# A change to a kernel

A Trainium2 kernel in Tile. Each change is traced through the code before it is run; then its result is given, and at the end why.

## The inputs

The reference program's inputs, by name, type and shape:

~~~text
x: float32 [2, 2048, 512]
ctx_1024: float32 [2, 77, 512]
mask_BxS2_ff1: float32 [2, 77]
g_xattn: float32 [2]
g_ffn: float32 [2]
L0_xattn_Wq: float32 [512, 512]
L0_xattn_bq: float32 [512]
L0_xattn_Wk: float32 [512, 512]
L0_xattn_bk: float32 [512]
L0_xattn_Wv: float32 [512, 512]
L0_xattn_bv: float32 [512]
L0_xattn_Wo: float32 [512, 512]
L0_xattn_bo: float32 [512]
L0_ffn_rhs: float32 [512, 512]
L1_xattn_Wq: float32 [1024, 512]
L1_xattn_Wk: float32 [1024, 512]
L1_xattn_Wv: float32 [1024, 512]
L1_xattn_Wo: float32 [512, 1024]
L1_xattn_bo: float32 [512]
L1_ffn_prototypes: float32 [32, 512]
L1_ffn_B: float32 [32, 16, 512]
L1_ffn_A: float32 [32, 512, 16]
L1_ffn_bias: float32 [32, 512]
L1_ffn_temp: float32 []
~~~

## The kernel

This version passes the check below. Parts that the changes do not touch are left out, as marked.

~~~python
import math
from contextlib import ExitStack
import numpy as np
import concourse.bacc as bacc
import concourse.bass as bass
import concourse.tile as tile
from concourse import bass_isa, bass_utils, mybir
from concourse._compat import with_exitstack
F16 = mybir.dt.float16
F32 = mybir.dt.float32
I32 = mybir.dt.int32
AF = mybir.ActivationFunctionType
ALU = mybir.AluOpType
AX = mybir.AxisListType
PSUM = bass.MemoryType.PSUM
DRAM = bass.MemoryType.DRAM
P = 128
D = 512
NB = 2
T = 2048
S = 77
H = 16
FL = H * S
NBLK = 10
FLP = NBLK * P
LO = FLP - P
MID = LO + FLP - FL
NT = NB * T // P
TPB = T // P
NE = 32
EPS = 1e-5
MAGIC = 12582912.0
LN15 = 15.0 * math.log(2.0)
BIG = 32768.0
G1 = [(0, 6), (6, 12), (12, 16)]
def blk_heads(b):
    lo = b * P
    hi = min(lo + P, FL) - 1
    return lo // S, hi // S + 1
def blk_rows(b):
    return min(P, FL - b * P)
class Clock:
    HOP = 0.0
    slack, infl = 0.0, 1.0
    SAME = {"PE": 0.0, "DVE": 0.127, "ACT": 0.143, "POOL": 0.096, "DMA": 0.0}
    OTHER = {"PE": 0.2, "DVE": 0.15, "ACT": 0.15, "POOL": 0.09, "DMA": 0.0}
    def __init__(self):
        self.free = {e: [[0.0, 1e9]] for e in ("PE", "DVE", "ACT", "POOL", "PORT")}
        self.acc, self.end, self.prog, self.warm, self.floor, self.dmas = {}, 0.0, [], 3.4, 0.0, []
        self.ops, self.last, self.log = [], [], []
    @staticmethod
    def span(ap):
        d = list(ap.ap)
        size = 2 if ap.dtype == F16 else 4
        off, p0, p1 = ap.offset, 0, 1
        if ap.space != DRAM:
            row, n = d.pop(0)
            p0, off = divmod(off, row)
            p1 = p0 + n
        return ap.tensor.name, off * size, (off + sum((n - 1) * s for s, n in d) + 1) * size, p0, p1
    def busy(self, t):
        return max([a[4] for q in self.acc.get(t.tensor.name, ()) for a in q], default=0.0)
    def when(self, ap):
        n, lo, hi, p0, p1 = self.span(ap)
        return max([a[4] for q in self.acc.get(n, ()) for a in q if lo < a[1] and hi > a[0]], default=0.0)
# ... lines 66 to 79 left out
    def spans(self, me, reads, writes):
        rd, wr = [self.span(v) for v in reads], [self.span(v) for v in writes]
        return rd, [(wr[0][0], 0, 2048, 0, P)] if me == "PE" else wr
    def probe(self, stages, reads, writes):
        eng, cost, port = stages[0]
        t = self.ready(eng, *self.spans(eng, reads, writes))
        return self.fit(self.free, eng, t, cost, port)[1] + cost
# ... lines 87 to 100 left out
    def seek(gaps, t, cost):
        i = len(gaps) - 1
        while i and gaps[i - 1][1] >= t + cost:
            i -= 1
        while max(gaps[i][0], t) + cost > gaps[i][1]:
            i += 1
        return i, max(gaps[i][0], t)
    def fit(self, free, me, t, cost, port):
        while True:
            i, f = self.seek(free[me], t, cost)
            if not port:
                return [(me, i)], f
            j, g = self.seek(free["PORT"], f, cost)
            if g <= f:
                return [(me, i), ("PORT", j)], f
            t = g
    @staticmethod
    def take(gaps, i, first, cost):
        s, e = gaps[i]
        gaps[i : i + 1] = [g for g in ([s, first], [first + cost, e]) if g[1] - g[0] > 0.03]
# ... lines 121 to 167 left out
    def refine(self, rounds):
# ... lines 169 to 171 left out
        for i, (_, deps) in enumerate(self.ops):
# ... lines 173 to 177 left out
        for _ in range(rounds):
# ... lines 179 to 184 left out
        return best
    def add(self, fn, stages, reads, writes, order, alts=None):
        alts = [([(e, c * (1.0 if e == "PE" else self.infl), g) for e, c, g in s], late, f)
                for s, late, f in alts or [(stages, 0.0, fn)]]
# ... lines 189 to 221 left out
def _cols(ap):
    n = 1
    for s in ap.shape[1:]:
        n *= s
    return n
class Engine:
    def __init__(self, e, name, clock):
        self.e, self.name, self.clock = e, name, clock
    def __getattr__(self, op):
        f = getattr(self.e, op)
        def call(*a, **k):
            outs, ins = self.parts(a, k)
            self.clock.add(lambda: f(*a, **k), self.stages(op, outs, ins, ALU.pow in a), ins, outs, self.name)
        return call
    @staticmethod
    def parts(a, k):
        aps = [v for v in a if hasattr(v, "tensor")]
        kws = {n: v for n, v in k.items() if hasattr(v, "tensor")}
        outs = [kws.pop(n) for n in ("out", "accum_out") if n in kws]
        if "out" not in k and aps:
            outs.insert(0, aps.pop(0))
        return outs, aps + list(kws.values())
    def stages(self, op, outs, ins, power=False):
        o = outs[0]
        n = _cols(o)
        if "dma" in op:
            tr = "transpose" in op
            b = n * o.shape[0] * (2 if o.dtype == F16 else 4)
            return [("HWDGE", 0.62 if tr else 0.45, 0.65),
                    ("DMA", 0.875e-3 * n if tr else b / 360e3, 0.95 + self.clock.slack)]
        nm = self.name
        if nm == "PE":
            return [(nm, max((4 if ins[0].dtype == F32 else 1) * n * 0.4167e-3 + 0.0037, 0.027), 0.0)]
        ni = max([n] + [_cols(v) for v in ins])
        ptr = sum(1 for v in ins[1:] if _cols(v) == 1)
        ps = any(v.space == PSUM for v in ins)
        if nm == "ACT":
            return [(nm, 0.095 + ni * 0.833e-3 + 0.093 * (ptr + (len(outs) > 1)) - 0.045 * ps, 0.0)]
        inner = [v for v in ins if v.space != PSUM and _cols(v) > 1]
        if nm == "DVE":
            c, two = 1.04e-3, o.space != PSUM and not ps and n > 1
            fast = op in ("tensor_copy", "tensor_scalar")
# ... lines 264 to 277 left out
def first_of(choices, *a):
    alts = []
    for e, op, late in choices:
        outs, ins = e.parts(a, {})
        st = e.stages(op, outs, ins)
        alts.append((st, late, lambda f=getattr(e.e, op): f(*a)))
    c = e.clock
    best = min(range(len(alts)), key=lambda i: c.probe(alts[i][0], ins, outs) + alts[i][1] * alts[i][0][0][1])
    st, late, fn = alts.pop(best)
    alts.insert(0, (st, late, fn))
    c.add(fn, st, ins, outs, choices[best][0].name, alts)
@with_exitstack
def flamingo(ctx: ExitStack, tc: tile.TileContext, I, out):
    nc = tc.nc
    opt = dict(first=(11, 10, 4, 4, 3),carve=('uuuu', 'utt'),bufs=(11, 12, 4, 5, 4, 2),pol=(9, 0, 0.2, 0, -0.5),pr=(10, 0, 5, 5, 0, 0, 0, 0),keep=5,bias=(1,0.6,1),win=-1,bonus=(0, 0, 0, -2),load='wk0 wv0 wk1_0 wq0 wk1_1 wo0 rhs wv1_1 wq1_1 wq1_0 wv1_0 wo1_0 wo1_1 At Bt',l1=1,res=(0, 1),ref=2,lat=(.05,.1,1),whole=(6,1,1,0,0))
    opt.update(I.get("_opt", {}))
    ck = Clock()
    ck.HOP, ck.slack, ck.infl = opt.get("lat", (0.18, 0.0, 1.0))
    V, SC, G, PE, SY = (Engine(e, n, ck) for e, n in (
        (nc.vector, "DVE"), (nc.scalar, "ACT"), (nc.gpsimd, "POOL"), (nc.tensor, "PE"), (nc.sync, "SP")))
    bias_ = opt.get("bias", (0.0, 0.0, 0.0))
    def tt(*a):
        first_of(((V, "tensor_tensor", bias_[0]), (G, "tensor_tensor", 0.0)), *a)
    def cpy(*a):
        first_of(((V, "tensor_copy", bias_[1]), (SC, "copy", 0.0)), *a)
    def zero(t):
        first_of(((V, "memset", bias_[2]), (G, "memset", 0.0)), t, 0.0)
    cp = ctx.enter_context(tc.tile_pool(name="cp", bufs=1))
    pp = ctx.enter_context(tc.tile_pool(name="pp", bufs=1))
    dr = ctx.enter_context(tc.tile_pool(name="dr", bufs=1, space=DRAM))
    psp = ctx.enter_context(tc.tile_pool(name="psp", bufs=1, space=PSUM))
    banks = [psp.tile([P, 512], F32, tag=f"bank{i}", name=f"bank{i}") for i in range(8)]
    dvb = banks.pop()
    def ct(name, shape, dt=F32):
        return cp.tile(shape, dt, tag=name, name=name)
    def mm(but=None):
        t = min((b for b in banks if b is not but), key=ck.busy)
        banks.remove(t)
        banks.append(t)
        return t
    slots = {}
    def slot_pool(tag, shape, dt, n):
        slots[tag] = {"free": [], "shape": shape, "dt": dt, "left": n, "n": 0}
    def acq(tag, keep=0):
        r = slots[tag]
        while r["left"] + len(r["free"]) <= keep:
            yield False
        if r["left"]:
            r["left"] -= 1
            r["n"] += 1
            t = cp.tile(r["shape"], r["dt"], tag=f"{tag}_{r['n']}", name=f"{tag}_{r['n']}")
            if tag == "pp":
                V.memset(t[:, FL:], 0.0)
            return t
        t = min(r["free"], key=ck.when)
        r["free"] = [q for q in r["free"] if q is not t]
        return t
    def rel(tag, t):
        slots[tag]["free"].append(t)
    def carve(t, tags):
        flat = t.rearrange("p a n -> p (a n)")
        o = 0
        for g in tags:
            g = {"u": "u", "E": "E", "p": "pp", "t": "pt"}[g]
            n = {"u": D, "E": FL, "pp": FLP // 2, "pt": FLP // 2}[g]
            v = flat[:, o : o + n]
            o += n
            if g == "pp":
                v = f16v(v)
                V.memset(v[:, FL:], 0.0)
            elif g == "pt":
                v = f16v(v).rearrange("p (a n) -> p a n", n=P)
            rel(g, v)
    def until(*names):
        while not all(sw.get(n) for n in names):
            yield False
    def f16v(t):
        return t.bitcast(F16)
    nx, nu, ne, npp, npt, nw = opt.get("bufs", (10, 17, 4, 4, 6, 4))
    n1 = opt.get("first", (10, 8, 4, 2, 2))
    for tag, shape, dt, n in (("x", [P, D], F32, n1[0]), ("u", [P, D], F32, n1[1]), ("E", [P, FL], F32, n1[2]),
                              ("pp", [P, FLP], F16, n1[3]), ("pt", [P, NBLK, P], F16, n1[4]),
                              ("W", [P, 4, D], F32, nw)):
        slot_pool(tag, shape, dt, n)
    def split(h, l, src, scale):
        SC.activation(h, src, AF.Copy, scale=scale)
        V.scalar_tensor_tensor(l, src, scale, h, ALU.mult, ALU.subtract)
# ... lines 365 to 372 left out
    unmagic = ct("unmagic", [P, 1])
    V.memset(unmagic, -MAGIC)
    mx = ct("mx", [P, 18 + P])
    V.memset(mx, 0.0)
    ipad = pp.tile([P, 320], F16, tag="ipad", name="ipad")
    V.memset(ipad, 0.0)
    G.affine_select(out=ipad[:, 96:224], in_=ipad[:, 96:224], compare_op=ALU.not_equal, fill=1.0,
                    base=0, pattern=[[-1, P]], channel_multiplier=1)
    eye = pp.tile([P, P], F32, tag="eye", name="eye")
    V.tensor_copy(eye, ipad[:, 96:224])
    ctxT = pp.tile([P, 4, NB, S], F32, tag="ctxT", name="ctxT")
    SY.dma_start(out=ctxT, in_=I["ctxT"].rearrange("(k p) b s -> p k b s", p=P))
    cols = ct("cols", [P, 16])
    SY.dma_start(out=cols, in_=I["cols"])
    bq, bk, bv, bo1 = (cols[:, i : i + 4] for i in range(0, 16, 4))
    row = pp.tile([P, D + NB * S + 5], F32, tag="row", name="row")
    mk = row[:, D : D + NB * S].rearrange("p (b s) -> p b s", b=NB)
    gv = row[:, D + NB * S : D + NB * S + 4]
    tmpb = row[:, D + NB * S + 4 :]
    def absmax(c0, src):
        n = len(src.shape) - 1
        V.tensor_reduce(mx[: src.shape[0], c0 : c0 + 1], src, (AX.X, AX.XY, AX.XYZ)[n - 1],
                        ALU.max, apply_absolute_value=True)
    def norm2(c0, src, junk=None):
        n = _cols(src)
        j = None
        if junk is None:
            j = yield from acq("E")
            junk = f16v(j)
        jv = junk[: src.shape[0], :n]
        if len(src.shape) == 3:
            jv = jv.rearrange("p (a b) -> p a b", a=src.shape[1])
        c = mx[: src.shape[0], c0 : c0 + 1]
        SC.activation(jv, src, AF.Square, accum_out=c)
        G.tensor_tensor(c, c, phalf[: src.shape[0], :1], ALU.pow)
        if j is not None:
            rel("E", j)
        yield True
    def gmax(name, c0, c1):
        k = c1 - c0
        am = ct(name, [P, k])
        cb = ct(name + "_r", [8, P])
        ps = mm()
        PE.transpose(ps[:, :P], mx[:, c0 : c0 + P], eye)
        V.tensor_reduce(cb[:k, :1], ps[:k, :P], AX.X, ALU.max)
        V.tensor_copy(cb[:k, 1:], cb[:k, :1].broadcast_to([k, P - 1]))
        ps = mm()
        PE.transpose(ps[:, :k], cb[:k, :], eye[:k, :k])
        V.tensor_scalar(am, ps[:, :k], 1e-15, None, ALU.max)
        return am
    def pow2_of(name, am):
        k = am.shape[-1]
        e = ct(name + "_e", [P, k])
        V.tensor_scalar(e.bitcast(I32), am.bitcast(I32), 0x7F800000, None, ALU.bitwise_and)
        s = ct(name + "_s", [P, k])
        V.reciprocal(s, e)
        V.tensor_scalar(s, s, 8192.0, None, ALU.mult)
        return s
    def bound(name, am, add=None):
        t = ct(name, [P, 1])
        V.tensor_tensor(t, am[:, 1:2], am[:, 2:3], ALU.max)
        V.tensor_scalar(t, t, am[:, 0:1], 64.0, ALU.mult, ALU.mult)
        if add is not None:
            V.tensor_tensor(t, t, add, ALU.add)
        V.tensor_scalar(t, t, 1e-15, None, ALU.max)
        return pow2_of(name + "2", t)
    W = {}
    A = ct("A", [P, 4, 2, FL], F16)
    U = ct("U", [P, NBLK, 2, D], F16)
    BB = ct("BB", [P, 4, 2, D], F16)
    AA = ct("AA", [P, 4, 2, D], F16)
    Bh, Bl, Ah, Al = BB[:, :, 0], BB[:, :, 1], AA[:, :, 0], AA[:, :, 1]
    def w32(t):
        return t.bitcast(F32).rearrange("p (k n) -> p k n", k=4)
# ... lines 447 to 464 left out
            def at(k):
                q = slots[k]
                return 0.0 if q["left"] else min([ck.when(t) for t in q["free"]], default=1e9)
# ... lines 468 to 480 left out
    def early_over():
        while not sw.get("late") or len(slots["Wu"]["free"]) < 2:
            yield False
    def wget(n):
        while n not in W:
            yield False
        return W[n]
    def wrel(n):
        rel(wtag[n], W.pop(n))
    def proj(wt, evac):
        for m2 in range(2):
            ps = mm()
            for m in range(2):
                mo = 2 * m2 + m
                o = ps[:, m * NB * S : (m + 1) * NB * S]
                for k in range(4):
                    PE.matmul(o, wt[:, k, mo * P : (mo + 1) * P], ctxT[:, k].rearrange("p b s -> p (b s)"),
                              start=(k == 0), stop=(k == 3))
            evac(m2, ps)
            yield True
    def evac_bias(dst, bias):
        def f(m2, ps):
            for m in range(2):
                mo = 2 * m2 + m
                SC.activation(dst[:, mo, :], ps[:, m * NB * S : (m + 1) * NB * S], AF.Identity,
                              bias=bias[:, mo : mo + 1])
        return f
    kst = ct("kst", [P, H, S], F16)
    v0 = ct("v0", [P, 2, NBLK, 96], F16)
    v0f = ct("v0f", [P, D], F16)
    wq0h = ct("wq0h", [P, 4, D], F16)
    wq0l = ct("wq0l", [P, 4, D], F16)
    wo0h = ct("wo0h", [P, 4, D], F16)
    wo0l = ct("wo0l", [P, 4, D], F16)
    c0 = ct("c0", [P, 1])
    c1 = ct("c1", [P, 1])
    kf = pp.tile([P, 4, NB * S], F32, tag="kf", name="kf")
    vf = pp.tile([P, 4, NB * S], F32, tag="vf", name="vf")
    kst1_d = dr.tile([P, H, S], F16, tag="kst_d", name="kst_d")
    kb_d = dr.tile([2, H, S], F16, tag="kb_d", name="kb_d")
    v01_d = dr.tile([P, 2 * NBLK * 96], F16, tag="v0_d", name="v0_d")
    v0f1_d = dr.tile([P, D], F16, tag="v0f_d", name="v0f_d")
    A1_d = dr.tile([P, 8, FL], F16, tag="A_d", name="A_d")
    U1_d = dr.tile([4, 2, P, FLP], F16, tag="U_d", name="U_d")
    S_ = {}
    tg = ct("tg", [P, 4])
    cf = ct("cf", [P, 1])
    gb0 = ct("gb0", [P, D])
    anyv = ct("anyv", [P, NB])
    sKb = ct("sKb", [P, NB])
    sBb = ct("sBb", [P, NB])
    def build_k(b, dst):
        t = yield from acq("E")
        hl = f16v(t)[:, : 8 * S].rearrange("p (a g s) -> p a g s", a=2, g=4)
        split(hl[:, 0], hl[:, 1], kf[:, :, b * S : (b + 1) * S], sKb[:, b : b + 1])
        m = kst[96:] if b == 0 else f16v(t)[96:, 8 * S : 8 * S + FL].rearrange("p (h s) -> p h s", s=S)
        cpy(m, mk[96:, b, :].unsqueeze(1).broadcast_to([32, H, S]))
        for i, a in enumerate((0, 1, 0)):
            for j in range(4):
                d = dst[32 * i : 32 * i + 32].rearrange("p (g j) s -> p g j s", j=4)
                SY.dma_start(out=d[:, :, j, :], in_=hl[32 * j : 32 * j + 32, a])
        yield True
        yield from until("bsel", "q")
        ps2 = mm(), mm()
        bl = f16v(t)[:4, 8 * S + FL : 16 * S + FL].rearrange("p (a g s) -> p a g s", a=2, g=4)
        for g2, ps in enumerate(ps2):
            for g in range(2):
                PE.matmul(ps[:4, g * S : (g + 1) * S], bsel[:, 2 * g2 + g, :], kf[:, 2 * g2 + g, b * S : (b + 1) * S],
                          start=True, stop=True)
            gs = slice(2 * g2, 2 * g2 + 2)
            split(bl[:, 0, gs], bl[:, 1, gs], ps[:4, : 2 * S].rearrange("p (g s) -> p g s", g=2), sBb[:4, b : b + 1])
        d = (kb_d if b == 0 else dst[96:98]).rearrange("a (g j) s -> j a g s", j=4)
        for a in range(2):
            SY.dma_start(out=d[:, a], in_=bl[:, a])
        if b == 0:
            SY.dma_start(out=dst[96:98], in_=kb_d)
        else:
            SY.dma_start(out=dst[98:], in_=m[2:])
        rel("E", t)
        yield True
    def prepK():
        w = yield from wget("wk0")
        yield from proj(w, evac_bias(kf, bk))
        wrel("wk0")
        absmax(0, kf)
        yield True
        S_["K"] = pow2_of("sK", gmax("amK", 0, 1))
        yield from until("row")
        V.tensor_scalar(sKb, anyv, S_["K"], None, ALU.mult)
        sw["kf"] = True
        yield from build_k(0, kst)
        sw["k"] = True
# ... lines 573 to 591 left out
    def prepQ():
# ... lines 593 to 603 left out
        V.tensor_scalar(sBb, anyv, c0, 1.0 / (512.0 * BIG), ALU.mult, ALU.mult)
        V.reciprocal(c0, c0)
        V.tensor_scalar(c0, c0, 512.0 * 32.0 ** -0.5, None, ALU.mult)
        sw["c0"] = True
        split(wq0h, wq0l, w, sWq)
        yield True
        wrel("wq0")
        sw["q"] = True
    def build_v(b, v0, v0f):
        for hl in range(2):
            vs = yield from acq("E")
            vbd = f16v(vs)[:, : 4 * 564].rearrange("p (g n) -> p g n", g=4)
            zero(vbd)
            for j in range(4):
                r = slice(32 * j, 32 * j + 32)
                c = slice(128 + j * S, 128 + (j + 1) * S)
                src = vf[r, :, b * S : (b + 1) * S]
                SC.activation(vbd[r, :, c], src, AF.Copy, scale=S_["V"][r, :])
                if hl:
                    V.scalar_tensor_tensor(vbd[r, :, c], src, S_["V"][r, :], vbd[r, :, c],
                                           ALU.mult, ALU.subtract)
            yield True
            for half in range(2):
                ps = mm()
                for q in range(5):
                    k = half * 5 + q
                    h0, h1 = blk_heads(k)
                    o = ps[:, q * 96 : q * 96 + 96]
                    gs = sorted({h // 4 for h in range(h0, h1)})
                    for i, g in enumerate(gs):
                        w0 = 128 + 128 * k - 308 * g
                        st = 96 - 32 * (4 * g - h0)
                        PE.matmul(o, vbd[:, g, w0 : w0 + 128], ipad[:, st : st + 96],
                                  start=(i == 0), stop=(i == len(gs) - 1))
                cpy(v0[:, hl, half * 5 : half * 5 + 5, :],
                        ps[:, :480].rearrange("p (q n) -> p q n", n=96))
                yield True
            rel("E", vs)
        V.memset(v0f, 0.0)
        h0, h1 = blk_heads(0)
        SC.copy(v0f[:, : (h1 - h0) * 32], v0[:, 0, 0, : (h1 - h0) * 32])
    def prepV():
        w = yield from wget("wv0")
        yield from proj(w, evac_bias(vf, bv))
        wrel("wv0")
        absmax(2, vf)
        yield True
        w = yield from wget("wo0")
        yield from norm2(3, w, wo0h.rearrange("p k n -> p (k n)"))
        yield True
        s1 = pow2_of("s1", gmax("am1", 2, 4))
        S_["V"], sWo = s1[:, 0:1], s1[:, 1:2]
        yield from until("row")
        V.tensor_tensor(c1, s1[:, 0:1], sWo, ALU.mult)
        V.reciprocal(c1, c1)
        V.tensor_tensor(c1, c1, tg[:, 0:1], ALU.mult)
        yield from build_v(0, v0, v0f)
        sw["v"] = True
        split(wo0h, wo0l, w, sWo)
        wrel("wo0")
        sw["o"] = True
        yield True
    def prep0b():
        yield from build_k(1, kst1_d)
        vs = yield from acq("E")
        v01 = f16v(vs)[:, : 2 * NBLK * 96].rearrange("p (a k n) -> p a k n", a=2, k=NBLK)
        fs = yield from acq("u")
        v0f1 = f16v(fs)[:, :D]
        yield from build_v(1, v01, v0f1)
        SY.dma_start(out=v01_d, in_=f16v(vs)[:, : 2 * NBLK * 96])
        SY.dma_start(out=v0f1_d, in_=v0f1)
        rel("E", vs)
        rel("u", fs)
        sw["0b"] = True
        yield True
    rsb = ct("rsb", [P, D])
# ... lines 680 to 685 left out
        ps = mm()
        for k in range(4):
            PE.transpose(ps[:, k * P : (k + 1) * P], rmx[:, k * P : (k + 1) * P], eye)
        sc = ct("rsc", [P, 2, 4])
# ... lines 690 to 710 left out
        sw["R"] = True
    c3 = ct("c3", [P, 1])
    c4 = ct("c4", [P, 1])
    def heads_of(kt):
        return kt.rearrange("p (m r s) -> p m r s", m=8, r=2)
    def compact(name):
        return pp.tile([P, 8, S], F32, tag=name, name=name)
    def pairs():
        kt = yield from acq("E")
        zero(kt)
        return kt
    def evac_heads(kt, kc, i):
        def f(m2, ps):
            p4 = ps[:, : 4 * S].rearrange("p (m b s) -> p m b s", m=2, b=2)
            mo = 4 * i + 2 * m2
            for r in range(2):
                rs = slice(64 * r, 64 * r + 64)
                cpy(heads_of(kt)[rs, mo : mo + 2, r, :], p4[rs, :, 0, :])
            cpy(kc[:, mo : mo + 2, :], p4[:, :, 1, :])
        return f
    def norm_heads(c0, c1, kt, kc, junk=None):
        yield from norm2(c0, kt, junk)
        yield from norm2(c1, kc, junk)
        V.tensor_tensor(mx[:, c0 : c0 + 1], mx[:, c0 : c0 + 1], mx[:, c1 : c1 + 1], ALU.max)
    def fold(ps, wof, m, kt, h0, h1):
        for pr in range(h0 // 2, h1 // 2):
            PE.matmul(ps[:, (2 * pr - h0) * S : (2 * pr - h0 + 2) * S], wof(pr)[:, m * P : (m + 1) * P],
                      kt[:, 2 * pr * S : 2 * (pr + 1) * S], start=True, stop=True)
    def prepA():
        yield from wget("wk1_0")
        kt = yield from pairs()
        kc = compact("k1")
        for i in range(2):
            w = yield from wget(f"wk1_{i}")
            yield from proj(w, evac_heads(kt, kc, i))
            wrel(f"wk1_{i}")
        yield from norm_heads(4, 7, kt, kc, A[:, 0].rearrange("p a n -> p (a n)"))
        yield True
        wq1 = []
        for i in range(2):
            w = yield from wget(f"wq1_{i}")
            yield from norm2(5 + i, w, A[:, 1 + i].rearrange("p a n -> p (a n)"))
            wq1.append(w)
            yield True
        sA = bound("sA", gmax("am2", 4, 7))
        S_["A"], S_["k1"] = sA, kc
        V.reciprocal(c3, sA)
        V.tensor_scalar(c3, c3, 2.0 ** -14, None, ALU.mult)
        yield True
        for h0, h1 in G1:
            for ki in range(4):
                ps = mm()
                fold(ps, lambda pr: wq1[pr // 4][:, pr % 4, :], ki, kt, h0, h1)
                split(A[:, ki, 0, h0 * S : h1 * S], A[:, ki, 1, h0 * S : h1 * S], ps[:, : (h1 - h0) * S], sA)
                yield True
        rel("E", kt)
        wrel("wq1_0")
        wrel("wq1_1")
        sw["A"] = True
    def prepU():
        yield from wget("wv1_0")
        kt = yield from pairs()
        kc = compact("v1")
        for i in range(2):
            w = yield from wget(f"wv1_{i}")
            yield from proj(w, evac_heads(kt, kc, i))
            wrel(f"wv1_{i}")
        yield from norm_heads(8, 16, kt, kc)
        absmax(11, bo1)
        yield True
        wo1 = []
        for i in range(2):
            w = yield from wget(f"wo1_{i}")
            yield from norm2(9 + i, w)
            wo1.append(w)
            yield True
        am3 = gmax("am3", 8, 12)
        sU = bound("sU", am3, am3[:, 3:4])
        S_["U"], S_["v1"] = sU, kc
        V.reciprocal(c4, sU)
        V.tensor_scalar(c4, c4, tg[:, 1:2], 2.0 ** -15, ALU.mult, ALU.mult)
        yield True
        yield from early_over()
        for m in range(4):
            hl = []
            for a in range(2):
                t = yield from acq("pp", 1 - a)
                hl.append(t)
            for h0, h1 in G1:
                ps = mm()
                fold(ps, lambda pr: wo1[pr // 4][:, pr % 4, :], m, kt, h0, h1)
                if h0 == 0:
                    V.tensor_scalar(ps[:, :S], ps[:, :S], bo1[:, m : m + 1], None, ALU.add)
                cs = slice(h0 * S, h1 * S)
                split(hl[0][:, cs], hl[1][:, cs], ps[:, : (h1 - h0) * S], sU)
                yield True
            cpy(hl[0][:, FL:], hl[0][:, LO:MID])
            cpy(hl[1][:, FL : 2 * FL - MID], hl[0][:, MID:FL])
            for a in range(2):
                SY.dma_start_transpose(U[:, :, a, m * P : (m + 1) * P], hl[a])
                rel("pp", hl[a])
            yield True
        rel("E", kt)
        wrel("wo1_0")
        wrel("wo1_1")
        sw["U"] = True
    def prep1b():
        kt = yield from pairs()
        for src, kc, sc, bias in ((I["wq1"], S_["k1"], S_["A"], None), (I["wo1T"], S_["v1"], S_["U"], bo1)):
            for r in range(2):
                rs = slice(64 * r, 64 * r + 64)
                cpy(heads_of(kt)[rs, :, r, :], kc[rs])
            yield True
            for pr in range(8):
                w = yield from acq("u")
                SY.dma_start(out=w, in_=src[pr * P : (pr + 1) * P, :])
                yield True
                c2 = slice(2 * pr * S, 2 * (pr + 1) * S)
                st = yield from acq("pp")
                sv = st[:, :FL].rearrange("p (m a n) -> p m a n", m=4, a=2)
                for m2 in range(2):
                    ps = mm()
                    for j in range(2):
                        m = 2 * m2 + j
                        o = ps[:, 2 * j * S : 2 * (j + 1) * S]
                        PE.matmul(o, w[:, m * P : (m + 1) * P], kt[:, c2], start=True, stop=True)
                        if bias is not None and pr == 0:
                            V.tensor_scalar(o[:, :S], o[:, :S], bias[:, m : m + 1], None, ALU.add)
                    ms = slice(2 * m2, 2 * m2 + 2)
                    split(sv[:, ms, 0, :], sv[:, ms, 1, :],
                          ps[:, : 4 * S].rearrange("p (k n) -> p k n", k=2), sc)
                    yield True
                rel("u", w)
                d = A1_d[:, :, c2] if bias is None else U1_d[:, :, :, c2].rearrange("m a p n -> p (m a) n")
                SY.dma_start(out=d, in_=sv.rearrange("p m a n -> p (m a) n"))
                if bias is not None and pr == 7:
                    c = FL - 2 * S
                    for a, t0, s0, s1 in ((0, FL, LO, MID), (1, FL, MID, FL), (1, 2 * FL - MID, MID, MID + FLP + MID - 2 * FL)):
                        SY.dma_start(out=U1_d[:, a, :, t0 : t0 + s1 - s0].rearrange("m p n -> p m n"),
                                     in_=sv[:, :, 0, s0 - c : s1 - c])
                rel("pp", st)
                yield True
        rel("E", kt)
        sw["1b"] = True
    mph = ct("mph", [P, 4, NE], F16)
    mpl = ct("mpl", [P, 4, NE], F16)
# ... lines 857 to 863 left out
    def prepM():
        ms = yield from acq("u")
        mp = ms[:, : 4 * NE].rearrange("p (k n) -> p k n", k=4)
        SY.dma_start(out=mp, in_=I["protoT"].rearrange("(k p) n -> p k n", p=P))
# ... lines 868 to 871 left out
        ones = pp.tile([P, P], F32, tag="ones", name="ones")
# ... lines 873 to 907 left out
        SC.activation(bst, bs, AF.Copy, scale=s4[:96, 3:4])
# ... lines 909 to 911 left out
        ps = mm()
# ... lines 913 to 923 left out
        sw["M"] = True
    x_t, small, ph = {}, {}, {}
    def sml(c, lo, hi):
        n = x_t[c].tensor.name
        if n not in small:
            small[n] = cp.tile([P, 168], F32, tag=f"s_{n}", name=f"s_{n}")
        return small[n][:, lo:hi]
    where_ = {}
    def pst(c, lo, hi):
        n = x_t[c].tensor.name
        i = where_.setdefault(n, len(where_))
        assert i < 12
        return dvb[:, 17 * i + lo : 17 * i + hi]
# ... lines 937 to 953 left out
        hl = yield from acq("u")
# ... lines 955 to 965 left out
    def probs_T(E, pack):
# ... lines 967 to 987 left out
        return PTh, PTl
    def softmax(E3, o, h0, h1, raw, nm, su, scale, shift):
        o3 = o.rearrange("p (h s) -> p h s", s=S)
        V.tensor_reduce(raw[:, h0:h1], o3, AX.X, ALU.max, negate=True)
        V.tensor_scalar(nm[:, h0:h1], raw[:, h0:h1], scale, shift, ALU.mult, ALU.add)
        for h in range(h0, h1):
            SC.activation(E3[:, h, :], o3[:, h - h0, :], AF.Exp, bias=nm[:, h : h + 1],
                          scale=scale, accum_out=su[:, h : h + 1])
    def mm12(ps, xv, wh, wl, stop=True):
        n = 0
        for x0, w_ in ((0, wh), (0, wl), (4, wh)):
            for k in range(4):
                PE.matmul(ps, xv[:, x0 + k, :], w_(k), start=(n == 0), stop=stop and n == 11)
                n += 1
    def L0(c):
# ... lines 1003 to 1011 left out
        ps = mm()
# ... lines 1013 to 1029 left out
        if c == TPB:
            while done["L0"] < TPB or not sw.get("0b"):
                yield False
            SY.dma_start(out=kst, in_=kst1_d)
            SY.dma_start(out=v0.rearrange("p a k n -> p (a k n)"), in_=v01_d)
            SY.dma_start(out=v0f, in_=v0f1_d)
            sw["L0"] = True
        while c > TPB and not sw.get("L0"):
            yield False
        yield from until("k")
        E = yield from acq("E", 0 if sw.get("U") else opt.get("res", (0, 0))[0])
        E3 = E.rearrange("p (h s) -> p h s", s=S)
        raw, nm, su = pst(c, 0, 16), sml(c, 32, 48), sml(c, 48, 64)
        for h0, h1 in G1:
# ... lines 1044 to 1055 left out
        on = yield from acq("u")
        ps = mm()
        n = 0
        for p_, v_ in ((PTh, 0), (PTh, 1), (PTl, 0)):
            for k in range(NBLK):
                h0, h1 = blk_heads(k)
                r = blk_rows(k)
                if n == 0:
                    PE.matmul(ps, p_[:, 0, :], v0f, start=True, stop=False)
                else:
                    PE.matmul(ps[:, h0 * 32 : h1 * 32], p_[:r, k, :],
                              v0[:r, v_, k, : (h1 - h0) * 32], start=False, stop=(n == 3 * NBLK - 1))
                n += 1
        rel("pt", PTh)
        rel("pt", PTl)
# ... lines 1071 to 1077 left out
        ps = mm()
# ... lines 1079 to 1086 left out
        V.tensor_reduce(am, xn, AX.X, ALU.max, apply_absolute_value=True)
# ... lines 1088 to 1091 left out
        SC.activation(xn, xn, AF.Identity, bias=magic, scale=iv)
        yield True
        hl = yield from acq("u")
        h = f16v(hl)[:, :D]
        SC.activation(h, xn, AF.Identity, bias=unmagic)
# ... lines 1097 to 1104 left out
        ps = mm()
# ... lines 1106 to 1112 left out
    def L1(c):
# ... lines 1114 to 1130 left out
        E = yield from acq("E", 0 if sw.get("U") else opt.get("res", (0, 0))[0])
        E3 = E.rearrange("p (h s) -> p h s", s=S)
        raw, nm, su = pst(c, 0, 16), sml(c, 32, 48), sml(c, 48, 64)
        for h0, h1 in G1:
# ... lines 1135 to 1148 left out
        ps = mm()
        banks.pop()
        for i, (p_, u_) in enumerate(((PTh, 0), (PTh, 1), (PTl, 0))):
# ... lines 1152 to 1163 left out
    def M1(c):
# ... lines 1165 to 1175 left out
        ps = mm()
# ... lines 1177 to 1183 left out
        V.max(wp[:, :8], nd)
        dd = sml(c, 12, 14)
        G.tensor_scalar(dd, m8[:, 0:2], -1.0, None, ALU.mult)
        G.tensor_tensor(dd, dd, phalf, ALU.pow)
        V.tensor_copy(top[:, 0:2], wp[:, 0:2])
        t = sml(c, 96, 128)
        V.match_replace(t, top, nd, 1.0)
        yield True
        e = sml(c, 14, 15)
        V.tensor_scalar(e, dd[:, 0:1], dd[:, 1:2], None, ALU.subtract)
        SC.activation(e, e, AF.Exp, scale=rt)
        r = sml(c, 15, 16)
        V.tensor_scalar(r, e, 1.0, None, ALU.add)
        V.reciprocal(r, r)
        V.tensor_scalar(e, e, r, None, ALU.mult)
        w = sml(c, 128, 160)
        V.tensor_scalar(n0, nd, m8[:, 0:1], r, ALU.is_equal, ALU.mult)
        V.tensor_scalar(wp, n0, e, None, ALU.max)
        V.scalar_tensor_tensor(w, t, 0.0, wp, ALU.is_gt, ALU.mult)
        yield True
        hw = yield from acq("u")
        ps = mm()
        mm12(ps, xv, lambda k: Bh[:, k, :], lambda k: Bl[:, k, :])
        rel("u", xT)
# ... lines 1208 to 1216 left out
        ps = mm()
# ... lines 1218 to 1223 left out
        SY.dma_start(out=out[b, r * P : (r + 1) * P, :], in_=xt)
        rel("x", x_t.pop(c))
        yield True
    def chain(c):
        while done["x"] != c:
            yield False
        xt = yield from acq("x")
        done["x"] += 1
        b, r = divmod(c, TPB)
        SY.dma_start(out=xt, in_=I["x"][b, r * P : (r + 1) * P, :])
        x_t[c] = xt
        yield True
        for i, f in enumerate((L0, F0, L1, M1)):
            ph[c] = i
            yield from f(c)
    def grow(dst):
        for i, t_ in enumerate(("x", "u", "E", "pp", "pt")):
            slots[t_]["left"] += dst[i] - size[i]
            size[i] = dst[i]
    def more():
        yield from until("loaded")
        cv = opt.get("carve", ("uuuu", "uuuu", "ppt", "ttt"))
        for i in range(nw):
            t = yield from acq("W")
            carve(t, cv[i])
        yield from until("M", "A", "U")
        grow(opt.get("mid", size))
        yield from until("1b")
        carve(S_["k1"], opt.get("c1", "u"))
        carve(S_["v1"], opt.get("c2", "u"))
        grow((nx, nu, ne, npp, npt))
    def second():
        yield from until("M")
        yield from prep0b()
        yield from prep1b()
    size = list(n1)
    def where(g):
        o = []
        while g is not None:
            o.append(f"{g.__name__}:{g.gi_frame.f_lineno}")
            g = g.gi_yieldfrom
        return o
    nch = opt.get("nch") or NT
    stg, late, age, urge, end = opt.get("pol", (9.0, 0.0, 0.5, 0.0, 0.0))
    pr = opt.get("pr", (0,) * 9)
# ... lines 1269 to 1272 left out
    bonus = opt.get("bonus", (0.0, 0.0, 0.0, 0.0))
    blocked, now, marks, fin = [], 0.0, {}, {}
    steps, win = {}, opt.get("win", 1.0)
    def step(j):
        return (j[2].__name__, j[3])
    def est(j):
        t = j[0] + (j[1] if j[2].__name__ != "chain" else 0.0)
        eng, cost = steps.get(step(j), ("", 0.0))
        for s, e in ck.free.get(eng, ()):
            if max(s, t) + cost <= e:
                return max(s, t)
        return t
    def key(j):
        if j[2].__name__ != "chain":
            return j[0] + j[1]
        return j[0] - bonus[ph.get(j[1], 0)] + (age if len(jobs) + len(blocked) > nx else end) * j[1]
    tab = opt.get("tab")
    span_ = {}
    def ident(j):
        return (j[2].__name__, j[1] if j[2].__name__ == "chain" else 0, j[3])
# ... lines 1293 to 1299 left out
        def prio(e, j):
            if j[2].__name__ != "chain":
                return (-1000.0, e)
            a_ = age if len(jobs) + len(blocked) > nx else end
            return (a_ * j[1] - bonus[ph.get(j[1], 0)], e)
# ... lines 1305 to 1359 left out
    for t, _, fn in sorted(prog, key=lambda q: q[:2]):
# ... lines 1361 to 1363 left out
def build(shapes, nch=None, opt=None):
    nc = bacc.Bacc("TRN2", target_bir_lowering=False, num_devices=1)
    I = {n: nc.dram_tensor(n + "_dram", list(s), F32, kind="ExternalInput").ap() for n, s in shapes.items()}
    I["_opt"] = dict(opt or {}, nch=nch)
    out = nc.dram_tensor("out_0_dram", [NB, T, D], F32, kind="ExternalOutput").ap()
    with tile.TileContext(nc, auto_bufs=True, schedule_with_timeline_sim=True) as tc:
        flamingo(tc, I, out)
    nc.finalize()
    return nc
# ... lines 1373 to 1396 left out
def kernel(**inputs):
    a = lay(inputs)
    nc = build({k: v.shape for k, v in a.items()})
    r = bass_utils.run_bass_kernel_spmd(nc, [{k + "_dram": v for k, v in a.items()}], core_ids=[0])
    return r.results[0]["out_0_dram"]
~~~

## The check

Each version is built for the chip and then run in the instruction-level simulator with its race detector on. The run must end, and the outputs must be finite and agree with the reference within bounds. A version can fail by a data race, a semaphore race, a deadlock, NaN or inf, wrong values, a read of memory that it has not written, or a refusal by the build. The simulator fills memory that was never written with NaN and refuses most reads of bytes that still belong to an earlier tile. Tile gives a tile its slot at its first write; tiles of one tag take their slots in the order in which the code first writes them, while other ready work may be reordered; a deadlock over slots is found when the kernel is built.

## Change 1, to the kernel above

~~~diff
--- before.py
+++ after.py
@@ -251,7 +251,8 @@
                     ("DMA", 0.875e-3 * n if tr else b / 360e3, 0.95 + self.clock.slack)]
         nm = self.name
         if nm == "PE":
-            return [(nm, max((4 if ins[0].dtype == F32 else 1) * n * 0.4167e-3 + 0.0037, 0.027), 0.0)]
+            half = ins[0].dtype == F32 and ins[1].shape[0] == 64
+            return [(nm, max((2 if half else 4 if ins[0].dtype == F32 else 1) * n * 0.4167e-3 + 0.0037, 0.027), 0.0)]
         ni = max([n] + [_cols(v) for v in ins])
         ptr = sum(1 for v in ins[1:] if _cols(v) == 1)
         ps = any(v.space == PSUM for v in ins)
@@ -289,7 +290,7 @@
 @with_exitstack
 def flamingo(ctx: ExitStack, tc: tile.TileContext, I, out):
     nc = tc.nc
-    opt = dict(first=(11, 10, 4, 4, 3),carve=('uuuu', 'utt'),bufs=(11, 12, 4, 5, 4, 2),pol=(9, 0, 0.2, 0, -0.5),pr=(10, 0, 5, 5, 0, 0, 0, 0),keep=5,bias=(1,0.6,1),win=-1,bonus=(0, 0, 0, -2),load='wk0 wv0 wk1_0 wq0 wk1_1 wo0 rhs wv1_1 wq1_1 wq1_0 wv1_0 wo1_0 wo1_1 At Bt',l1=1,res=(0, 1),ref=2,lat=(.05,.1,1),whole=(6,1,1,0,0))
+    opt = dict(first=(11, 10, 3, 4, 3),carve=('uuuu', 'utt'),bufs=(11, 11, 4, 5, 4, 2),pol=(9, 0, 0.2, 0, -0.5),pr=(10, 0, 5, 5, 0, 0, 0, 0),keep=5,bias=(1,0.6,1),win=-1,bonus=(0, 0, 0, -2),load='wk0 wv0 wk1_0 wq0 wk1_1 wo0 rhs wv1_1 wq1_1 wq1_0 wv1_0 wo1_0 wo1_1 At Bt',l1=1,res=(0, 1),ref=2,lat=(.05,.1,1),whole=(6,1,1,0,0))
     opt.update(I.get("_opt", {}))
     ck = Clock()
     ck.HOP, ck.slack, ck.infl = opt.get("lat", (0.18, 0.0, 1.0))
@@ -373,6 +374,7 @@
     unmagic = ct("unmagic", [P, 1])
     V.memset(unmagic, -MAGIC)
     mx = ct("mx", [P, 18 + P])
+    cb = ct("cb", [8, P])
     V.memset(mx, 0.0)
     ipad = pp.tile([P, 320], F16, tag="ipad", name="ipad")
     V.memset(ipad, 0.0)
@@ -411,7 +413,6 @@
     def gmax(name, c0, c1):
         k = c1 - c0
         am = ct(name, [P, k])
-        cb = ct(name + "_r", [8, P])
         ps = mm()
         PE.transpose(ps[:, :P], mx[:, c0 : c0 + P], eye)
         V.tensor_reduce(cb[:k, :1], ps[:k, :P], AX.X, ALU.max)
@@ -507,7 +508,6 @@
         return f
     kst = ct("kst", [P, H, S], F16)
     v0 = ct("v0", [P, 2, NBLK, 96], F16)
-    v0f = ct("v0f", [P, D], F16)
     wq0h = ct("wq0h", [P, 4, D], F16)
     wq0l = ct("wq0l", [P, 4, D], F16)
     wo0h = ct("wo0h", [P, 4, D], F16)
@@ -519,7 +519,6 @@
     kst1_d = dr.tile([P, H, S], F16, tag="kst_d", name="kst_d")
     kb_d = dr.tile([2, H, S], F16, tag="kb_d", name="kb_d")
     v01_d = dr.tile([P, 2 * NBLK * 96], F16, tag="v0_d", name="v0_d")
-    v0f1_d = dr.tile([P, D], F16, tag="v0f_d", name="v0f_d")
     A1_d = dr.tile([P, 8, FL], F16, tag="A_d", name="A_d")
     U1_d = dr.tile([4, 2, P, FLP], F16, tag="U_d", name="U_d")
     S_ = {}
@@ -609,7 +608,7 @@
         yield True
         wrel("wq0")
         sw["q"] = True
-    def build_v(b, v0, v0f):
+    def build_v(b, v0):
         for hl in range(2):
             vs = yield from acq("E")
             vbd = f16v(vs)[:, : 4 * 564].rearrange("p (g n) -> p g n", g=4)
@@ -639,9 +638,6 @@
                         ps[:, :480].rearrange("p (q n) -> p q n", n=96))
                 yield True
             rel("E", vs)
-        V.memset(v0f, 0.0)
-        h0, h1 = blk_heads(0)
-        SC.copy(v0f[:, : (h1 - h0) * 32], v0[:, 0, 0, : (h1 - h0) * 32])
     def prepV():
         w = yield from wget("wv0")
         yield from proj(w, evac_bias(vf, bv))
@@ -657,7 +653,7 @@
         V.tensor_tensor(c1, s1[:, 0:1], sWo, ALU.mult)
         V.reciprocal(c1, c1)
         V.tensor_tensor(c1, c1, tg[:, 0:1], ALU.mult)
-        yield from build_v(0, v0, v0f)
+        yield from build_v(0, v0)
         sw["v"] = True
         split(wo0h, wo0l, w, sWo)
         wrel("wo0")
@@ -667,13 +663,9 @@
         yield from build_k(1, kst1_d)
         vs = yield from acq("E")
         v01 = f16v(vs)[:, : 2 * NBLK * 96].rearrange("p (a k n) -> p a k n", a=2, k=NBLK)
-        fs = yield from acq("u")
-        v0f1 = f16v(fs)[:, :D]
-        yield from build_v(1, v01, v0f1)
+        yield from build_v(1, v01)
         SY.dma_start(out=v01_d, in_=f16v(vs)[:, : 2 * NBLK * 96])
-        SY.dma_start(out=v0f1_d, in_=v0f1)
         rel("E", vs)
-        rel("u", fs)
         sw["0b"] = True
         yield True
     rsb = ct("rsb", [P, D])
@@ -711,40 +703,35 @@
         sw["R"] = True
     c3 = ct("c3", [P, 1])
     c4 = ct("c4", [P, 1])
-    def heads_of(kt):
-        return kt.rearrange("p (m r s) -> p m r s", m=8, r=2)
     def compact(name):
-        return pp.tile([P, 8, S], F32, tag=name, name=name)
-    def pairs():
-        kt = yield from acq("E")
-        zero(kt)
-        return kt
-    def evac_heads(kt, kc, i):
+        return pp.tile([P, NB, 8, S], F32, tag=name, name=name)
+    def evac_heads(kc, i):
         def f(m2, ps):
-            p4 = ps[:, : 4 * S].rearrange("p (m b s) -> p m b s", m=2, b=2)
             mo = 4 * i + 2 * m2
-            for r in range(2):
-                rs = slice(64 * r, 64 * r + 64)
-                cpy(heads_of(kt)[rs, mo : mo + 2, r, :], p4[rs, :, 0, :])
-            cpy(kc[:, mo : mo + 2, :], p4[:, :, 1, :])
+            cpy(kc[:, :, mo : mo + 2, :], ps[:, : 4 * S].rearrange("p (m b s) -> p b m s", m=2, b=2))
         return f
-    def norm_heads(c0, c1, kt, kc, junk=None):
-        yield from norm2(c0, kt, junk)
-        yield from norm2(c1, kc, junk)
-        V.tensor_tensor(mx[:, c0 : c0 + 1], mx[:, c0 : c0 + 1], mx[:, c1 : c1 + 1], ALU.max)
-    def fold(ps, wof, m, kt, h0, h1):
-        for pr in range(h0 // 2, h1 // 2):
-            PE.matmul(ps[:, (2 * pr - h0) * S : (2 * pr - h0 + 2) * S], wof(pr)[:, m * P : (m + 1) * P],
-                      kt[:, 2 * pr * S : 2 * (pr + 1) * S], start=True, stop=True)
+    def fold(wof, kc, b, prs, ms):
+        a = mm()
+        ps2 = a, mm(a)
+        o = 0
+        for m in ms:
+            for pr in prs:
+                for r in range(2):
+                    rs = slice(64 * r, 64 * r + 64)
+                    PE.matmul(ps2[r][:, o : o + S], wof(pr)[rs, m * P : (m + 1) * P], kc[rs, b, pr, :],
+                              start=True, stop=True)
+                o += S
+        return [ps[:, :o] for ps in ps2]
+    def head2(t, pr0, n, r):
+        return t[:, 2 * pr0 * S : 2 * (pr0 + n) * S].rearrange("p (m r s) -> p m r s", m=n, r=2)[:, :, r, :]
     def prepA():
         yield from wget("wk1_0")
-        kt = yield from pairs()
         kc = compact("k1")
         for i in range(2):
             w = yield from wget(f"wk1_{i}")
-            yield from proj(w, evac_heads(kt, kc, i))
+            yield from proj(w, evac_heads(kc, i))
             wrel(f"wk1_{i}")
-        yield from norm_heads(4, 7, kt, kc, A[:, 0].rearrange("p a n -> p (a n)"))
+        yield from norm2(4, kc.rearrange("p b m s -> p (b m s)"), A[:, 0].rearrange("p a n -> p (a n)"))
         yield True
         wq1 = []
         for i in range(2):
@@ -757,25 +744,24 @@
         V.reciprocal(c3, sA)
         V.tensor_scalar(c3, c3, 2.0 ** -14, None, ALU.mult)
         yield True
-        for h0, h1 in G1:
+        for i in range(2):
             for ki in range(4):
-                ps = mm()
-                fold(ps, lambda pr: wq1[pr // 4][:, pr % 4, :], ki, kt, h0, h1)
-                split(A[:, ki, 0, h0 * S : h1 * S], A[:, ki, 1, h0 * S : h1 * S], ps[:, : (h1 - h0) * S], sA)
+                ps2 = fold(lambda pr: wq1[pr // 4][:, pr % 4, :], kc, 0, range(4 * i, 4 * i + 4), (ki,))
+                for r, ps in enumerate(ps2):
+                    split(head2(A[:, ki, 0], 4 * i, 4, r), head2(A[:, ki, 1], 4 * i, 4, r),
+                          ps.rearrange("p (m s) -> p m s", s=S), sA)
                 yield True
-        rel("E", kt)
         wrel("wq1_0")
         wrel("wq1_1")
         sw["A"] = True
     def prepU():
         yield from wget("wv1_0")
-        kt = yield from pairs()
         kc = compact("v1")
         for i in range(2):
             w = yield from wget(f"wv1_{i}")
-            yield from proj(w, evac_heads(kt, kc, i))
+            yield from proj(w, evac_heads(kc, i))
             wrel(f"wv1_{i}")
-        yield from norm_heads(8, 16, kt, kc)
+        yield from norm2(8, kc.rearrange("p b m s -> p (b m s)"))
         absmax(11, bo1)
         yield True
         wo1 = []
@@ -796,13 +782,13 @@
             for a in range(2):
                 t = yield from acq("pp", 1 - a)
                 hl.append(t)
-            for h0, h1 in G1:
-                ps = mm()
-                fold(ps, lambda pr: wo1[pr // 4][:, pr % 4, :], m, kt, h0, h1)
-                if h0 == 0:
-                    V.tensor_scalar(ps[:, :S], ps[:, :S], bo1[:, m : m + 1], None, ALU.add)
-                cs = slice(h0 * S, h1 * S)
-                split(hl[0][:, cs], hl[1][:, cs], ps[:, : (h1 - h0) * S], sU)
+            for i in range(2):
+                ps2 = fold(lambda pr: wo1[pr // 4][:, pr % 4, :], kc, 0, range(4 * i, 4 * i + 4), (m,))
+                if i == 0:
+                    V.tensor_scalar(ps2[0][:, :S], ps2[0][:, :S], bo1[:, m : m + 1], None, ALU.add)
+                for r, ps in enumerate(ps2):
+                    split(head2(hl[0], 4 * i, 4, r), head2(hl[1], 4 * i, 4, r),
+                          ps.rearrange("p (m s) -> p m s", s=S), sU)
                 yield True
             cpy(hl[0][:, FL:], hl[0][:, LO:MID])
             cpy(hl[1][:, FL : 2 * FL - MID], hl[0][:, MID:FL])
@@ -810,17 +796,11 @@
                 SY.dma_start_transpose(U[:, :, a, m * P : (m + 1) * P], hl[a])
                 rel("pp", hl[a])
             yield True
-        rel("E", kt)
         wrel("wo1_0")
         wrel("wo1_1")
         sw["U"] = True
     def prep1b():
-        kt = yield from pairs()
         for src, kc, sc, bias in ((I["wq1"], S_["k1"], S_["A"], None), (I["wo1T"], S_["v1"], S_["U"], bo1)):
-            for r in range(2):
-                rs = slice(64 * r, 64 * r + 64)
-                cpy(heads_of(kt)[rs, :, r, :], kc[rs])
-            yield True
             for pr in range(8):
                 w = yield from acq("u")
                 SY.dma_start(out=w, in_=src[pr * P : (pr + 1) * P, :])
@@ -828,17 +808,14 @@
                 c2 = slice(2 * pr * S, 2 * (pr + 1) * S)
                 st = yield from acq("pp")
                 sv = st[:, :FL].rearrange("p (m a n) -> p m a n", m=4, a=2)
-                for m2 in range(2):
-                    ps = mm()
-                    for j in range(2):
-                        m = 2 * m2 + j
-                        o = ps[:, 2 * j * S : 2 * (j + 1) * S]
-                        PE.matmul(o, w[:, m * P : (m + 1) * P], kt[:, c2], start=True, stop=True)
-                        if bias is not None and pr == 0:
-                            V.tensor_scalar(o[:, :S], o[:, :S], bias[:, m : m + 1], None, ALU.add)
-                    ms = slice(2 * m2, 2 * m2 + 2)
-                    split(sv[:, ms, 0, :], sv[:, ms, 1, :],
-                          ps[:, : 4 * S].rearrange("p (k n) -> p k n", k=2), sc)
+                ps2 = fold(lambda _: w, kc, 1, (pr,), range(4))
+                if bias is not None and pr == 0:
+                    for m in range(4):
+                        o = ps2[0][:, m * S : (m + 1) * S]
+                        V.tensor_scalar(o, o, bias[:, m : m + 1], None, ALU.add)
+                for r, ps in enumerate(ps2):
+                    rs = slice(r * S, (r + 1) * S)
+                    split(sv[:, :, 0, rs], sv[:, :, 1, rs], ps.rearrange("p (m s) -> p m s", s=S), sc)
                     yield True
                 rel("u", w)
                 d = A1_d[:, :, c2] if bias is None else U1_d[:, :, :, c2].rearrange("m a p n -> p (m a) n")
@@ -850,7 +827,6 @@
                                      in_=sv[:, :, 0, s0 - c : s1 - c])
                 rel("pp", st)
                 yield True
-        rel("E", kt)
         sw["1b"] = True
     mph = ct("mph", [P, 4, NE], F16)
     mpl = ct("mpl", [P, 4, NE], F16)
@@ -926,7 +902,7 @@
     def sml(c, lo, hi):
         n = x_t[c].tensor.name
         if n not in small:
-            small[n] = cp.tile([P, 168], F32, tag=f"s_{n}", name=f"s_{n}")
+            small[n] = cp.tile([P, 128], F32, tag=f"s_{n}", name=f"s_{n}")
         return small[n][:, lo:hi]
     where_ = {}
     def pst(c, lo, hi):
@@ -1032,7 +1008,6 @@
                 yield False
             SY.dma_start(out=kst, in_=kst1_d)
             SY.dma_start(out=v0.rearrange("p a k n -> p (a k n)"), in_=v01_d)
-            SY.dma_start(out=v0f, in_=v0f1_d)
             sw["L0"] = True
         while c > TPB and not sw.get("L0"):
             yield False
@@ -1060,11 +1035,8 @@
             for k in range(NBLK):
                 h0, h1 = blk_heads(k)
                 r = blk_rows(k)
-                if n == 0:
-                    PE.matmul(ps, p_[:, 0, :], v0f, start=True, stop=False)
-                else:
-                    PE.matmul(ps[:, h0 * 32 : h1 * 32], p_[:r, k, :],
-                              v0[:r, v_, k, : (h1 - h0) * 32], start=False, stop=(n == 3 * NBLK - 1))
+                PE.matmul(ps[:, h0 * 32 : h1 * 32], p_[:r, k, :], v0[:r, v_, k, : (h1 - h0) * 32],
+                          start=(n == 0), stop=(n == 3 * NBLK - 1), skip_group_check=True)
                 n += 1
         rel("pt", PTh)
         rel("pt", PTl)
@@ -1186,7 +1158,7 @@
         G.tensor_scalar(dd, m8[:, 0:2], -1.0, None, ALU.mult)
         G.tensor_tensor(dd, dd, phalf, ALU.pow)
         V.tensor_copy(top[:, 0:2], wp[:, 0:2])
-        t = sml(c, 96, 128)
+        t = sml(c, 64, 96)
         V.match_replace(t, top, nd, 1.0)
         yield True
         e = sml(c, 14, 15)
@@ -1196,7 +1168,7 @@
         V.tensor_scalar(r, e, 1.0, None, ALU.add)
         V.reciprocal(r, r)
         V.tensor_scalar(e, e, r, None, ALU.mult)
-        w = sml(c, 128, 160)
+        w = sml(c, 96, 128)
         V.tensor_scalar(n0, nd, m8[:, 0:1], r, ALU.is_equal, ALU.mult)
         V.tensor_scalar(wp, n0, e, None, ALU.max)
         V.scalar_tensor_tensor(w, t, 0.0, wp, ALU.is_gt, ALU.mult)
@@ -1247,10 +1219,12 @@
             t = yield from acq("W")
             carve(t, cv[i])
         yield from until("M", "A", "U")
+        carve(S_["k1"][:, 0], opt.get("c1", "u"))
+        carve(S_["v1"][:, 0], opt.get("c2", "u"))
         grow(opt.get("mid", size))
         yield from until("1b")
-        carve(S_["k1"], opt.get("c1", "u"))
-        carve(S_["v1"], opt.get("c2", "u"))
+        carve(S_["k1"][:, 1], opt.get("c1", "u"))
+        carve(S_["v1"][:, 1], opt.get("c2", "u"))
         grow((nx, nu, ne, npp, npt))
     def second():
         yield from until("M")
~~~

### Trace

1. The diff in order.
   - `stages`: a cost of 2 for an fp32 matmul with 64 contraction rows.
   - `opt`: initial `E` 4 to 3, final `u` 12 to 11.
   - `cb`: one shared [8, P] tile instead of one per `gmax` call.
   - `v0f`, `v0f1_d`, their fills and their DMAs are removed, and `build_v` loses an argument.
   - `compact` becomes [P, NB, 8, S]; `heads_of`, `pairs`, `norm_heads` and `kt` go.
   - `evac_heads` is one copy. `fold` issues 64-row matmuls into two banks. `head2` is new.
   - `prepA`, `prepU`, `prep1b` use the new `fold`.
   - `sml` tile 168 to 128 columns, `t` to 64..96, `w` to 96..128.
   - L0's PV loop: `start=(n == 0)` on a narrow output, with `skip_group_check=True`.
   - `more`: the two halves of `k1` and `v1` are carved at separate times.

2. Cost line: `ins[1].shape[0]`. `parts` takes the output off, so a matmul leaves stationary and moving operands, and a transpose leaves data and `eye`. Index 1 exists for every printed PE call. The figure steers modelled time.

3. Can the shared `cb` be overwritten or read stale? A call writes `cb[:k, :1]`, then `cb[:k, 1:]`, then transposes `cb[:k, :]`. For k = 1, 2, 3 and 4 the rows read are exactly those just written. `gmax` contains no `yield`. The next call's reduce is a write after the earlier transpose's read of the same tile, which Tile tracks. Its name enters the clock as `cb`, with spans as for `mx`. The body of `ready` is left out. On the printed lines this closes.

4. Projection evacuation. `proj` puts block m at `m * 154`, with b then s inside. `"p (m b s) -> p b m s"` gives [128, 2, 2, 77], and the destination `kc[:, :, mo : mo + 2, :]` has the same shape. mo takes 0, 2 for i = 0 and 4, 6 for i = 1, so all 8 pairs of both halves are written before the norm reads them. The operand is PSUM to SBUF on VectorE or ScalarE, both allowed.

5. Norms. `norm2(4, ...)` has n = 1232, and its junk `A[:, 0]` has 2464 fp16 columns, so it fits. The norm over both b is at least the old maximum of the two, so `bound` stays an upper bound. The scale can fall by a power of two; `c3` and `c4` use its reciprocal. In `prepU` the junk is an `E` slot of 2464 fp16. Columns 7 and 16 lose only temporary use: `gmax("am2", 4, 7)` reads 4..6 and `am3` reads 8..11. Finite and within range.

6. Does `fold` put two row tiles in one bank? `a = mm()` then `mm(a)` excludes `a`, so `ps2[0]` and `ps2[1]` differ. r = 0 uses partitions 0..63 and r = 1 uses 64..127, and each bank receives one r only. The Trainium skill's PSUM page warns that different row tiles must not write one bank at once. A later fold may give a bank the other r, but the split that reads the earlier contents must finish first, and that read waited on the earlier matmuls. The hazard is ordered away.

7. `fold` operands. `wof(pr)[rs, m*P:(m+1)*P]` is [64, 128] and `kc[rs, b, pr, :]` is [64, 77], both starting at 0 or both at 64. The output is [128, 77] fp32 at column o. With four products o reaches 308, 1232 bytes, inside a 2 KiB bank. Each matmul is its own start/stop, so clearing bits elsewhere in the bank loses no sum. The old `kt` held zeros in the other half, so each product equals the old one.

8. Destinations. For i = 0, `head2` takes columns 0..615, and r = 0 picks heads 0, 2, 4, 6 while r = 1 picks 1, 3, 5, 7. For i = 1 it is 616..1231, heads 8..15. All 1232 columns are covered, so the later copies from `LO:MID` and `MID:FL` read written bytes. Bias: head 0 is `ps2[0][:, :S]` at i = 0. In `prep1b` the order is m outer with one pair, so `m * S` of `ps2[0]` is head 0 of block m. `sv[:, :, 0, rs]` is [128, 4, 77], matching `"p (m s)"`; r = 0 and 1 fill 154 columns before the DMA.

9. Does the narrow start leave stale data in L0? n = 0, k = 0: heads 0..1, columns 0..63, start. The PSUM page says this clears bits over the whole bank on written quadrants; the output has all 128 partitions, so all four. k = 1: heads 1..3, columns 32..127; 32..63 add, 64..127 overwrite and set. A middle trip, k = 5: rows 640..767, heads 8..9, columns 256..319; head 8 adds to k = 4's part and head 9 overwrites. k = 9: 80 rows, heads 14..15, up to column 511. The passes n = 10..29 add, and n = 29 stops. The sum is right without `v0f`, and nothing printed reads `v0f` any more. The group check is explicitly skipped.

10. Early carving. `carve(S_["k1"][:, 0], "u")` flattens [P, 8, 77] to 616 columns and releases 512. Is b = 0 still read? `fold(..., kc, 0, ...)` runs only before `sw["A"]` and `sw["U"]`, and `more` waits for both. `prep1b` reads b = 1, columns 616..1231, disjoint from 0..511, and b = 1 is carved only after `1b`. It starts at 2464 bytes, 77 × 32, so the 32-byte alignment of a transpose holds relative to the tile start. Old reads are ordered before new writes by byte tracking.

11. `E` with three slots. The removed `pairs` held one slot in each of `prepA`, `prepU` and `prep1b`. The largest printed nesting left is `prep0b`: `vs` plus the one in `build_v`, two of three. `norm2` takes one and returns it. Chains release theirs in unprinted lines. Could chains hold all three while waiting for `U`, which needs one for `norm2`? The L1 lines before its acquire are left out, so this stays unproved; no printed line shows such a cycle.

12. Banks: `mm(a)` needs two in the list. Seven are there, and L1 pops one per open accumulation; no printed line drains them to one.

13. `sml`: `t` 64..95, `w` 96..127; printed users are 12..16 and 32..64. The places of `nd`, `n0`, `wp`, `m8` and `top` are left out. If one lay in 64..96 or past 128 it would clash, but nothing printed shows it.

14. Space: `k1` and `v1` add 2 × 2464 = 4928 bytes. Removed: `u` 2048, `v0f` 1024, `sml` 11 × 160 = 1760, and at least three `cb` of 512 = 1536, together 6368. The total shrinks.

15. Weighing: no fault is shown. The riskiest new access is the pair of row-tile matmuls, closed by `ps2 = a, mm(a)`. Next is the narrow start in L0, closed by the whole-bank bit clear. The remaining doubt is the unprinted `sml` columns and the slot schedule with three `E`. The forecast is that the check passes.

Verdict before the run: it passes the check (chance of passing: 84 in 100).

### Result

The version produced NaN or inf.

~~~text
NonfiniteError: pp_1_177 has 4083 nonfinite elements, 10.35663555194805%
~~~

## Trying a fix

The message names `pp_1_177`; 4083 elements at 10.3566% make 39424 = 128 × 308, one [128, 4, 77] half. In `prep1b`, the patched `fold` fills both banks, but `for r, ps in enumerate(ps2)` has `yield True` inside. After r = 0's `split` the job is suspended while `ps2[1]` is still unread. `mm` keeps no reservation: it may hand that bank to another job, whose matmuls are recorded first. On resumption, r = 1's `split` scales foreign values by `sc` into fp16, likely overflowing. Formerly each `mm()` and its `split` had no yield between them. A repair can record both reads before yielding. Moving the yield out of the loop does this without a bank reservation; `prepA` and `prepU` already yield after both splits.

~~~diff
--- before.py
+++ after.py
@@ -817,5 +817,5 @@
                     rs = slice(r * S, (r + 1) * S)
                     split(sv[:, :, 0, rs], sv[:, :, 1, rs], ps.rearrange("p (m s) -> p m s", s=S), sc)
-                    yield True
+                yield True
                 rel("u", w)
                 d = A1_d[:, :, c2] if bias is None else U1_d[:, :, :, c2].rearrange("m a p n -> p (m a) n")
~~~

Both banks are now filled and read within one uninterrupted step, so no other job can be given `ps2[1]` before its split is recorded; later writers are ordered after that read. Space, tile counts and arithmetic stay the same. One yield fewer per pair shifts the interleaving of jobs, with three `E` slots and seven banks. Left-out `sml` columns could still hide a second fault, but the printed evidence favours a pass. Chance of passing: 88 in 100.

The patched version passed the check.

The pass confirms that the yield between the two splits was the fault; the one-line patch was tested alone. It cures it: both reads are recorded before control leaves, though the patched version was not run on a chip. It gives up one suspension point per `pr` and no part of the change. Overflow, and which job took the bank, stay unshown. `build_k`, `prepA` and `prepU` read their banks before yielding, so no other printed place that takes two banks needs mending.

## Why change 1 failed

The rule comes from the code: a bank from `mm()` is its taker's only until a later `mm()` returns it again, and after a `yield` any other job may make that call, unless the bank is popped from `banks`. Before the change, `prep1b` took one bank per `m2` and issued its `split` before yielding; L1 holds its bank with `banks.pop()`. A chip would be harmed too: the overwrite stands in the program, and semaphores enforce that order (not run).

The trace in hindsight. No step visited the `yield True` inside the `r` loop of `prep1b`. Step 8 went from "r = 0 and 1 fill 154 columns" straight to the DMA, as if nothing ran between. Step 6 is false: "the split that reads the earlier contents must finish first" assumed that the split was already issued when the bank was retaken. In `prep1b` it was not, and Tile orders a later read after the overwrite, not before it. Step 12 counted banks but did not ask how long each is held.

The printed code showed it: `banks.remove(t)` followed by `banks.append(t)` leaves the bank available, and `prepA` and `prepU` place their yield after the `r` loop, as the patched version of `prep1b` now does. Step 15 is false where it says "no fault is shown", and it named the wrong riskiest access; the line `ps2 = a, mm(a)` separates the two banks only from each other.

To carry over. When a generator takes one or more PSUM banks from a rotation that other jobs share, check that every use of each bank is issued before anything can take it again, which here means before the next `yield`, or that the bank is removed from the rotation.
